# A change to a kernel

A Trainium2 kernel in raw Bass. Each change is traced through the code before it is run; then its result is given, and at the end why.

## The inputs

The reference program's inputs, by name, type and shape:

~~~text
x: float32 [8, 256, 256]
cond_64: float32 [8, 64]
fside_16xSxS_0: float32 [16, 256, 256]
mask_BxS_bk0: bool [8, 256]
L0_cond_wt: float32 [8, 256]
L0_cond_wg: float32 [8, 64]
L0_cond_w_gate: float32 [8, 256, 128]
L0_cond_w_up: float32 [8, 256, 128]
L0_cond_w_down: float32 [8, 128, 256]
L0_cond_sw_gate: float32 [256, 256]
L0_cond_sw_up: float32 [256, 256]
L0_cond_sw_down: float32 [256, 256]
L0_ffn_Wg: float32 [256, 8]
L0_ffn_bg: float32 [8]
L0_ffn_W1: float32 [8, 256, 512]
L0_ffn_b1: float32 [8, 512]
L0_ffn_W2: float32 [8, 512, 256]
L0_ffn_b2: float32 [8, 256]
L1_cond_g_in: float32 [256]
L1_cond_null_attn_bias: float32 [16]
L1_cond_Wq: float32 [256, 1024]
L1_cond_Wkv: float32 [256, 128]
L1_cond_Wo: float32 [1024, 256]
L1_cond_g_out: float32 [256]
L1_ffn_gate_w: float32 [16, 256]
L1_ffn_expert_bias: float32 [16]
L1_ffn_w1: float32 [16, 128, 256]
L1_ffn_b1: float32 [16, 128]
L1_ffn_w2: float32 [16, 256, 128]
L1_ffn_b2: float32 [16, 256]
L1_ffn_w3: float32 [16, 128, 256]
L1_ffn_b3: float32 [16, 128]
L1_ffn_sw1: float32 [256, 256]
L1_ffn_sb1: float32 [256]
L1_ffn_sw2: float32 [256, 256]
L1_ffn_sb2: float32 [256]
L1_ffn_sw3: float32 [256, 256]
L1_ffn_sb3: float32 [256]
~~~

## The kernel

This version passes the check below. Parts that the changes do not touch are left out, as marked.

~~~python
from contextlib import ExitStack
import concourse.bass as bass
from concourse import mybir
F32 = mybir.dt.float32
F16 = mybir.dt.float16
I32 = mybir.dt.int32
U32 = mybir.dt.uint32
U8 = mybir.dt.uint8
ALU = mybir.AluOpType
ACT = mybir.ActivationFunctionType
AX_X = mybir.AxisListType.X
P = 128
BATCH, SEQ, DIM = 8, 256, 256
# ... lines 14 to 19 left out
PAIR = 2
DEEP = 3
ROWS_DEEP = 2 * PAIR * DEEP
HEADS, DH = 16, 64
QT = SEQ // P
KEYS0, KEYS1 = 1 + P, 1 + SEQ
# ... lines 26 to 29 left out
KEYS = KEYS0 + KEYS1
# ... lines 31 to 39 left out
ZROW = DIM + 8
# ... lines 41 to 47 left out
def wait(eng, sem, value):
    if not isinstance(value, int) or value > 0:
        eng.wait_ge(sem, value)
def steps(eng, n, body, lead, lag, first=RING, by=RING):
# ... lines 52 to 60 left out
def one(ap, i):
    return ap[:, bass.ds(i, 1), :].rearrange("p o n -> p (o n)")
# ... lines 63 to 73 left out
        self.before = list(ring.count)
# ... lines 75 to 77 left out
        self.after = list(ring.count)
class Stage:
    def __init__(self, sem, name, experts, src, loads, eps):
        self.name, self.E, self.NT, self.src, self.loads, self.eps = name, experts, slot_tiles(experts), src, loads, eps
# ... lines 82 to 136 left out
class Attention:
    def __init__(self, sem, loads):
# ... lines 139 to 148 left out
        self.bias_ready = sem("c_bias_ready")
# ... lines 150 to 162 left out
        self.bm_ready = sem("c_bm_ready")
# ... lines 164 to 176 left out
def build(nc, io):
    ctx = ExitStack()
    with ctx:
# ... lines 180 to 189 left out
        x2 = sb("x2", [P, TT, DIM])
# ... lines 191 to 203 left out
        c_wq, c_wkv, c_vT, c_wo, c_bias = carve(region_ac, [2048, 256, SEQ, 2048, HEADS * KEYS])
# ... lines 205 to 207 left out
        c_bias = c_bias.rearrange("p (h n) -> p h n", h=HEADS)
        b_w1, b_w2, b_b1, b_b2 = carve(region_bd, [RING * 1024, 8192, 32, 2048])
        b_w1 = b_w1.rearrange("p (r n) -> p r n", r=RING)
        b_w2 = b_w2.rearrange("p (e k n) -> p e k n", e=8, k=4)
        b_b1 = b_b1.rearrange("p (e n) -> p e n", e=8)
        b_b2 = b_b2.rearrange("p (e n) -> p e n", e=8)
        d_w13, d_w2, d_s13, d_s2, d_b13, d_b2, d_sb13, c_kT, _, d_wr = carve(
            region_bd, [8192, 4096, 1024, 512, 32, 4096, 4, KEYS1 + 1, 2 * P, DEEP * PAIR * 2 * KD * P])
        c_x2b = d_w13[:, 6144:8192]
        d_w13 = d_w13.rearrange("p (e k n) -> p e k n", e=16, k=KD)
        d_w2 = d_w2.rearrange("p (e n) -> p e n", e=16)
        d_s13 = d_s13.rearrange("p (k n) -> p k n", k=KD)
        d_s2 = d_s2.rearrange("p (k n) -> p k n", k=2)
        d_b13 = d_b13.rearrange("p (j e) -> p j e", j=2)
        d_stage, d_tmp = carve(d_wr, [2 * 2 * QT * ZROW, 960])
        stage_zero = d_stage[:, 0:ZROW]
        stage_flat = d_stage
        d_stage = d_stage.rearrange("p (r c i n) -> p r c i n", r=2, c=2, i=QT)
        t_raw, t_key, t_tmp, t_oh, t_top, t_den, t_pos, t_dest, t_cmp, t_cnt, t_val, t_row = carve(
            d_tmp, [32, 32, 64, 64, 4, 4, 32, 8, 256, 64, 64, 64])
        t_dest = t_dest.bitcast(U32).rearrange("p (r n) -> p r n", r=2)
        d_wr = d_wr.rearrange("p (r n) -> p r n", r=DEEP * PAIR)
        c_x1, c_x2a = carve(d_b2, [8 * PIECE, 8 * PIECE])
        d_b2 = d_b2.rearrange("p (e n) -> p e n", e=16)
        d_free, d_hT, d_parts = carve(region_ac, [KD * TOKENS, 2 * CHUNKS * QUAD * P, KEPT * 2 * QUAD * P])
        rows, inner, ys, gat = carve(work, [ROWS_DEEP * DIM, 2560, RING * DIM, 2048])
        d_rows = rows[:, 0:ROWS * ZROW].rearrange("p (r n) -> p r n", r=ROWS)
        rows = rows.rearrange("p (r n) -> p r n", r=ROWS_DEEP)
        xr = rows[:, ROWS:ROWS + RING, :]
        sum_rows = rows[:, 0:2 * SUMMED, :].rearrange("p (t c) n -> p t c n", c=2)
        xrT = inner[:, 0:512]
        b_xT, b_hT = carve(inner, [512, 2048])
        xT, hT = carve(inner, [DEEP * PAIR * DIM, RING * PAIR * P])
        logitsT = hT.rearrange("p (r n) -> p r n", r=2)
        xT = xT.rearrange("p (r i k n) -> p r i k n", r=DEEP, i=PAIR, k=KD)
        hT = hT.rearrange("p (r i n) -> p r i n", r=RING, i=PAIR)
        b_xT = b_xT.rearrange("p (r k n) -> p r k n", r=2, k=KD)
        b_hT = b_hT.rearrange("p (r n) -> p r n", r=RING)
        xrT = xrT.rearrange("p (r k n) -> p r k n", r=2, k=KD)
        gat_flat = gat
        rt_a, rt_b = Route(carve, gat), Route(carve, inner[:, 512:2560])
        eq_tile = ys[:, 0:768].bitcast(F16)
        eq_row = work[:, 0:TT * P].bitcast(F16).rearrange("p (k n) -> p k n", k=2 * TT)
        ys = ys.rearrange("p (r n) -> p r n", r=RING)
        d_ys = gat.rearrange("p (r n) -> p r n", r=ROWS)
        gat = gat.rearrange("p (r c n) -> p r c n", r=RING, c=2)
        (c_xn, c_xnT, c_qr, c_bm, c_sc, c_p, c_nullo, c_oT, c_mp, c_small, c_gat, c_v, c_rec) = carve(
            work, [512, 1024, 512, 4 * KEYS, 2 * KEYS, 4 * KEYS, DIM, 3 * SEQ, KEYS, 24, 1024, 2 * QT * DH, 4])
        c_gat = c_gat.rearrange("p (r c n) -> p r c n", r=QT, c=2)
        c_xn = c_xn.rearrange("p (i n) -> p i n", i=QT)
        c_xnT = c_xnT.rearrange("p (o k n) -> p o k n", o=2, k=KD)
        c_qr = c_qr.rearrange("p (r n) -> p r n", r=2)
        c_v = c_v.rearrange("p (r j n) -> p r j n", r=2, j=QT)
        c_x1 = c_x1.rearrange("p (r b n q) -> p r b n q", r=2, b=4, q=32)
        c_x2 = [t.rearrange("p (r a n q) -> p r a n q", r=2, a=4, q=32)[:, r, :, :, :] for t in (c_x2a, c_x2b) for r in range(2)]
        c_bm = c_bm.rearrange("p (r n) -> p r n", r=4)
        c_sc = c_sc.rearrange("p (r n) -> p r n", r=2)
        c_p = c_p.rearrange("p (r o n) -> p r o n", r=2, o=2)
        c_oT = c_oT.rearrange("p (r n) -> p r n", r=3)
# ... lines 267 to 272 stand in the diff
        inv_c = sb("inv_c", [P, 2, 48])
        slot_u = sb("slot_u", [P, 2 * TT], U32)
        home_f = sb("home_f", [P, 48])
        gates = sb("gates", [P, 2, TT])
        len_te = slot_tiles(16) + 1
        tile_tab = sb("tile_tab", [1, 2, len_te], I32)
        tile_expert, tile_start = tile_tab[:, 0, :], tile_tab[:, 1, :]
        d_sel = sb("d_sel", [P, 2, TT])
        id_d = sb("id_d", [P, 2, TT])
        region_of = sb("region_of", [P, 16])
        tile_col = sb("tile_col", [P, 3])
        ramp = sb("ramp", [P, 20])
        d_hot = sb("d_hot", [P, 2, 80], F16)
        ident = sb("ident", [P, P])
        before16 = sb("before16", [P, P], F16)
        ones16 = sb("ones16", [P, P], F16)
        iota_p16 = sb("iota_p16", [P, P], F16)
        iota_t = sb("iota_t", [P, 48])
        iota_128 = sb("iota_128", [P, 48])
        token_id1 = sb("token_id1", [P, 2, TT])
        past_row = sb("past_row", [P, 48])
        rank8 = sb("rank8", [P, 16])
        not_first = sb("not_first", [P, 8, TT])
        ones_f = sb("ones_f", [P, P])
        a_wt = sb("a_wt", [P, KD, 8])
        b_wg = sb("b_wg", [P, KD, 8])
        b_bg = sb("b_bg", [P, 8])
        d_gw = sb("d_gw", [P, KD, 16])
        d_eb = sb("d_eb", [P, 16])
        condT = sb("condT", [64, BATCH])
        a_wgT = sb("a_wgT", [64, 8])
        cg = sb("cg", [64, BATCH, 8])
        lg_g = sb("lg_g", [P, BATCH, 8])
        g_in = sb("g_in", [P, KD])
        d_sb2 = sb("d_sb2", [P, DIM])
        g_out = sb("g_out", [P, DIM])
        nvb = sb("nvb", [P, DH])
        nv2 = sb("nv2", [P, 1])
        nk2 = sb("nk2", [P, 1])
        nullb = sb("nullb", [P, HEADS])
        mask8 = sb("mask8", [P, BATCH, SEQ], U8)
        in_stats = sb("in_stats", [P, QT, 6])
        in_mv = sb("in_mv", [P, QT, 2])
        in_rstd = sb("in_rstd", [P, QT])
        in_shift = sb("in_shift", [P, QT])
        out_stats = sb("out_stats", [P, QT, 6])
        out_mv = sb("out_mv", [P, QT, 2])
        out_rstd = sb("out_rstd", [P, QT])
        out_shift = sb("out_shift", [P, QT])
        minus_half = sb("minus_half", [P, QT])
        psX = ctx.enter_context(nc.psum_tensor("psX", [P, 512], F32))
        psH = ctx.enter_context(nc.psum_tensor("psH", [P, 2, 512], F32))
        psHT = ctx.enter_context(nc.psum_tensor("psHT", [P, 2, 512], F32))
        psS = (psH, psHT)
        route_raw, route_key, route_tmp = (psH[:, 0, a:a + 32] for a in (400, 432, 464))
        psY = ctx.enter_context(nc.psum_tensor("psY", [P, 512], F32))
        psL = ctx.enter_context(nc.psum_tensor("psL", [P, 512], F32))
        psM = ctx.enter_context(nc.psum_tensor("psM", [P, 512], F32))
# ... lines 331 to 348 left out
        def dram_tile(dram, t):
            return by_tile(dram)[bass.ds(t, 1), :, :].rearrange("o p d -> (o p) d")
# ... lines 351 to 375 left out
        def stage(name, experts, src, loads, eps):
            s = Stage(sem, name, experts, src, 16 * loads, eps)
# ... lines 378 to 397 left out
        fB = ffn("bf", B.NT, 512, 4, "gelu", st=B,
                 w_in=lambda j, k, r: b_w1[:, r, (k * 4 + j) * P:(k * 4 + j + 1) * P],
                 w_out=lambda j, e: b_w2[:, bass.ds(e, 1), j, :].rearrange("p o n -> p (o n)"),
                 b_in=lambda e: one(b_b1, e).unsqueeze(2).to_broadcast([P, 4, P]), b_out=lambda e: one(b_b2, e))
        fD = ffn("df", D.NT, 256, 1, "silu", st=D,
                 w_in=lambda j, k, t: d_wr[:, t % (DEEP * PAIR), k * 2 * P + j * P:k * 2 * P + (j + 1) * P],
                 w_out=lambda j, e: one(d_w2, e), b_in=lambda j, e: d_b13[:, j, bass.ds(e, 1)], b_out=lambda e: one(d_b2, e))
# ... lines 405 to 417 left out
        D.shared = shared("ds", D.tokT_ready, QUAD // QT, d_x_of, d_hT, d_parts, d_s13, d_s2, d_sb13)
# ... lines 419 to 422 left out
        fA.w_ring, fA.w_of = a_wr, lambda e: a_gu[:, bass.ds(e, 1), :, :].rearrange("p o k n -> p (o k n)")
        fD.w_ring, fD.w_of = d_wr, lambda e: d_w13[:, bass.ds(e, 1), :, :].rearrange("p o k n -> p (o k n)")
# ... lines 425 to 430 left out
        class Experts:
# ... lines 432 to 434 left out
            def fetch(self, s0, o):
                if live(s0, o, self.f.n):
                    self.eng.reg_load(self.registers[o % self.depth], tile_expert[0:1, bass.ds(s0 + o, 1)])
# ... lines 438 to 756 left out
        def load_broadcast(eng, dst, name, s):
            ap = dst.rearrange("p a n -> p (a n)") if dst.ndim == 3 else dst
# ... lines 759 to 816 left out
        def ask_w1(eng, experts, f, s0, o):
            experts.fetch(s0, o)
            e = experts.of(o)
            eng.dma_start(b_w1[:, o % RING, :], io["b_w1"][bass.ds(e, 1), :, :].rearrange("o p n -> (o p) n")
# ... lines 821 to 868 left out
        def dve_ffn_pairs(dve, f):
# ... lines 870 to 885 left out
            def results(p):
                n, stored = len(f.tiles(p)), f.st.slots_stored
                dve.wait_ge(f.y_mm, p + 1)
                if f.st is D:
                    dst = d_ys[:, PAIR * (p % RING):PAIR * (p % RING) + n, :]
# ... lines 891 to 893 left out
                else:
                    dst = ys[:, PAIR * (p % 2):PAIR * (p % 2) + n, :]
                    if p >= 2:
                        wait_dma(dve, stored, 0, p - 2)
                if f.b_out is None:
                    nc.vector.tensor_copy(dst, pair_y[p % 2][:, 0:n, :]).then_inc(f.y_out, 1)
                else:
                    for t in f.tiles(p):
                        i = t % PAIR
                        last = nc.vector.tensor_tensor(dst[:, i, :], pair_y[p % 2][:, i, :], f.b_out(experts.of(t)), ALU.add)
# ... lines 904 to 965 left out
        def dve_second_choice(dve, st, first):
# ... lines 967 to 973 left out
            v.tensor_tensor(sc, lg, w1[:, part].unsqueeze(2).to_broadcast([P, m, E]), ALU.subtract).then_inc(st.exp_wanted, 1)
        def dve_route(dve, st):
# ... lines 976 to 1013 left out
            done(v.tensor_tensor(base_e, end_e, nt_e, ALU.subtract))
# ... lines 1015 to 1024 left out
            done(v.tensor_tensor(slot_f, slot_f, st.rt.row_f, ALU.subtract))
# ... lines 1026 to 1088 left out
        def pool_gather_rows(pool, st, first, last):
# ... lines 1090 to 1094 left out
            for t in range(first, last):
# ... lines 1096 to 1100 left out
                pool.indirect_dma_start(out=slot_rows(f, t), out_offset=None, in_=st.src,
                                        in_offset=bass.IndirectOffsetOnAxis(ap=inv[:, t:t + 1], axis=0)).then_inc(landed, 16)
        def pool_scatter_rows(pool, st, t):
# ... lines 1104 to 1106 left out
            pool.indirect_dma_start(out=st.pair_dram, out_offset=bass.IndirectOffsetOnAxis(ap=home[:, t:t + 1], axis=0),
                                    in_=ys[:, t % RING, :], in_offset=None).then_inc(st.slots_stored.sems[t % RING], 16)
        def pool_scatter_results(pool, st):
            f = st.ffn
            for t in range(st.NT):
# ... lines 1112 to 1114 left out
                pool.indirect_dma_start(out=st.pair_dram, out_offset=bass.IndirectOffsetOnAxis(ap=home[:, t:t + 1], axis=0),
                                        in_=d_ys[:, t % ROWS, :], in_offset=None).then_inc(st.slots_stored.sems[t % ROWS], 16)
        def sp_load_rows(sp, st):
# ... lines 1118 to 1121 left out
            for t in range(f.n):
# ... lines 1123 to 1128 left out
                sp.dma_start(d_rows[:, t % ROWS, :], d_in[bass.ds(row, P), :]).then_inc(f.loaded.sems[t % ROWS], 16)
# ... lines 1130 to 1154 left out
        def pool_gather_results(pool, st):
            pool.wait_ge(st.routed, st.all_routed)
            wait_dmas(pool, st.slots_stored)
            for t in range(TT):
                if t >= RING:
                    pool.wait_ge(st.combined, t - RING + 1)
                for c in range(2):
                    pool.indirect_dma_start(out=gat[:, t % RING, c, :], out_offset=None, in_=st.slot_dram,
                                            in_offset=bass.IndirectOffsetOnAxis(ap=slot_u[:, c * TT + t:c * TT + t + 1], axis=0)
                                            ).then_inc(st.gathered.sems[t % RING], 16)
        def pair_rows(st, t):
            pairs = st.pair_dram[0:PAIRS, :].rearrange("(c t p) d -> t p c d", c=2, p=P)
            return pairs[bass.ds(t, 1), :, :, :].rearrange("o p c d -> (o p) c d")
# ... lines 1168 to 1178 left out
        C = Attention(sem, 16 * 5)
        first_pair = Use(tokens_stored, 1)
        C.blocks_stored = Use(RingOf((tokens_stored, 0, 2)), NPAIR * BATCH)
        C.blocks_loaded = Use(RingOf((tokens_stored, 2, 4)), NPAIR * BATCH)
# ... lines 1183 to 1196 left out
        def pe_scores(pe, p, j, b):
# ... lines 1198 to 1201 left out
            for i, (a, z) in enumerate(((0, KEYS0), (KEYS0, KEYS))):
# ... lines 1203 to 1323 left out
                    pe_z_counts(pe, b - 2, route_key)
                if j == 7 and last:
                    pe_z_turn(pe, b - 1)
                if j == 5 and not last:
                    pe_kv(pe, b + 1, 1 - odd)
                if j == 7 and not last:
                    pe_v_turn(pe, b + 1)
                over = (j + 3) // NPAIR
                if not (last and over):
                    pe_queries(pe, p + 3, (j + 3) % NPAIR, (odd + over) % 2, b + over)
                if j == 4 and not last:
                    pe_rows(pe, b + 1)
                if s >= 1 and j != 5:
                    pe_out(pe, s - 1, (s - 1) % NPAIR, (s - 1) // NPAIR)
        def batches(eng, batch):
            for b in range(BATCH):
                batch(eng, b, b % 2, b == 0, b == BATCH - 1)
        def pe_attention(pe):
            pe_null(pe)
            pe_keep_clock(pe, 64)
            pe_rows(pe, 0)
            pe_kv(pe, 0, 0)
            pe_queries(pe, 0, 0, 0, 0)
            pe_queries(pe, 1, 1, 0, 0)
            pe_v_turn(pe, 0)
            pe_scores(pe, 0, 0, 0)
            pe_queries(pe, 2, 2, 0, 0)
            batches(pe, pe_batch)
            pairs = NPAIR * BATCH
            for j in range(NPAIR - LAG, NPAIR):
                pe_sum(pe, pairs - NPAIR + j, j, BATCH - 1)
                if j == NPAIR - LAG:
                    pe_z_logits(pe, BATCH - 2, psX)
                pe_out(pe, pairs - NPAIR + j - 1, j - 1, BATCH - 1)
            pe_out(pe, pairs - 1, NPAIR - 1, BATCH - 1)
        def act_rowsT(act, b, odd):
            act.wait_ge(C.xn_turned, b + 1)
            wait(act, C.kv_mm, b - 1)
            for k in range(KD):
                nc.scalar.activation(c_xnT[:, odd, k, :], rows_x[:, k, :, :].rearrange("p i n -> p (i n)"), ACT.Identity,
                                     scale=g_in[:, k:k + 1]).then_inc(C.xnT_ready, 1)
        def act_normal_rows(act, b):
            act.wait_ge(C.in_shifted, b + 1)
            wait(act, C.xn_turned, b)
            for i in range(QT):
                nc.scalar.activation(c_xn[:, i, :], one(x2[:, :, :], 2 * b + i), ACT.Identity, scale=in_rstd[:, i:i + 1],
                                     bias=in_shift[:, i:i + 1]).then_inc(C.xn_ready, 1)
        def act_out(act, b):
            act.wait_ge(C.out_shifted, b + 1)
            for i in range(QT):
                row = one(acc[:, :, :], 2 * b + i)
                nc.scalar.activation(row, row, ACT.Identity, scale=out_rstd[:, i:i + 1], bias=out_shift[:, i:i + 1]).then_inc(C.z_step, 1)
        def act_kv(act, b):
            act.wait_ge(C.kv_mm, b + 1)
            wait(act, C.s_mm, 8 * b)
            for half in (slice(0, DH), slice(DH, P)):
                nc.scalar.copy(c_kT[half, 1:KEYS1].rearrange("p (i b k) -> p i b k", i=QT, b=4),
                               keys_values_x[0:DH, :].rearrange("p (i k b) -> p i b k", i=QT, b=4)).then_inc(C.kvT_ready, 1)
# ... lines 1382 to 1390 stand in the diff
            wait(act, C.s_mm, k - 1)
            nc.scalar.mul(c_qr[:, j % 2, :], psY[:, 0:SEQ], -(float(DH) ** -0.5)).then_inc(C.qr_ready, 1)
        def act_exp(act, p, j, o):
            act.wait_ge(C.score_ready, 2 * p + ORDER.index(o) + 1)
            wait(act, C.blocks_turned, 3 * (p - 2) + ORDER.index(o) + 1)
            for i, (a, z) in enumerate(((0, KEYS0), (KEYS0, KEYS))):
                nc.scalar.activation(c_p[:, j % 2, o, a:z], c_sc[:, o, a:z], ACT.Exp, scale=-1.0,
                                     bias=c_min[:, o, i:i + 1], accum_out=c_sum[:, j % 2, o, i:i + 1]
                                     ).then_inc(C.p_ready, 1)
        def act_load_d(act, p):
            if p < 8:
                act.dma_start(d_w2[:, 2 * p:2 * p + 2, :], io["d_w2"][:, 2 * p:2 * p + 2, :]).then_inc(D.weights_loaded, 16)
            elif p < 12:
                dst, name = ((d_s13, "d_s13"), (d_s2, "d_s2"), (d_sb13, "d_sb13"), (d_b13, "d_b13"))[p - 8]
                act.dma_start(dst, io[name]).then_inc(D.weights_loaded, 16)
        def act_load_pairs(act, b):
            wait(act, B.combined, 2 * b)
            for i in range(QT):
                act.dma_start(c_gat[:, i, :, :], pair_rows(B, 2 * b + i)).then_inc(C.pairs_loaded, 16)
        def act_zT(act, b):
            act.wait_ge(D.tok_turned, b + 1)
            nc.scalar.copy(acc[:, QT * b:QT * b + QT, :].rearrange("p i n -> p (i n)"), psX[:, :]).then_inc(D.tokT_ready, 1)
        def act_dispatch_end(act):
            sh = D.shared
            act_shared_keep(act, sh, 0)
            act_zT(act, BATCH - 1)
            act_shared_keep(act, sh, 1)
            act_shared_keep(act, sh, 2)
            act.wait_ge(D.exp_wanted, 1)
            nc.scalar.activation(d_sel[:, :, :], d_sel[:, :, :], ACT.Sigmoid).then_inc(D.exp_done, 1)
            nc.scalar.activation(in_mv[:, :, 0], in_mv[:, :, 0], ACT.Silu).then_inc(D.exp_done, 1)
            act_shared_keep(act, sh, 3)
        def act_batch(act, b, odd, first, last):
            for j in range(NPAIR):
                p = 8 * b + j
# ... lines 1426 to 1449 stand in the diff
            nc.scalar.activation(a_wgT[:, :], a_wgT[:, :], ACT.Exp)
            act_normal_rows(act, 0)
            act_rowsT(act, 0, 0)
            act_kv(act, 0)
            act_mask(act, 0)
            act_queries(act, 0, 0)
            act_queries(act, 1, 1)
            act_queries(act, 2, 2)
            for o in ORDER:
                act_exp(act, 0, 0, o)
            batches(act, act_batch)
            act_out(act, BATCH - 1)
        def dve_first_batch(dve):
            for i, landed in enumerate((first_pair.sems[0], C.pairs_loaded)):
                row = x2[:, i, :]
                dve.wait_ge(landed, first_pair.after[0] if i == 0 else 16)
                nc.vector.scalar_tensor_tensor(out=row, in0=c_gat[:, i, 0, :], scalar=gates[:, 0, i:i + 1], in1=row,
                                               op0=ALU.mult, op1=ALU.add).then_inc(B.combine_step, 1)
                dve.wait_ge(B.combine_step, i + 1)
                nc.vector.scalar_tensor_tensor(out=row, in0=c_gat[:, i, 1, :], scalar=gates[:, 1, i:i + 1], in1=row,
                                               op0=ALU.mult, op1=ALU.add).then_inc(B.combined, 1)
                dve.wait_ge(B.combined, i + 1)
                nc.vector.bn_stats(in_stats[:, i, :], row).then_inc(C.row_step, 1)
        def dve_row_stats(dve, b):
            for i in range(QT):
                nc.vector.bn_stats(in_stats[:, i, :], one(x2[:, :, :], 2 * b + i)).then_inc(C.row_step, 1)
        def dve_row_moments(dve, b):
            wait(dve, C.in_shifted, b)
            for i in range(QT):
                nc.vector.bn_aggr(in_mv[:, i, :], in_stats[:, i, :]).then_inc(C.row_step, 1)
        def dve_row_variances(dve, b):
            dve.wait_ge(C.row_step, 4 * b + 4)
            wait(dve, C.xn_ready, 2 * b)
            nc.vector.tensor_scalar(in_rstd[:, :], in_mv[:, :, 1:2].rearrange("p i o -> p (i o)"), LN_EPS, None, ALU.add
                                    ).then_inc(C.var_done, 1)
        def dve_v(dve, b):
            dve.wait_ge(C.v_turned, b + 1)
            wait(dve, C.pv_mm, 8 * (b - 1))
            nc.vector.scalar_tensor_tensor(out=c_v[:, b % 2, :, :], in0=values_x, scalar=1.0,
                                           in1=nvb[:, :].unsqueeze(1).to_broadcast([P, QT, DH]), op0=ALU.mult, op1=ALU.subtract
                                           ).then_inc(C.v_ready, 1)
        def dve_scores_wait(dve, p):
            dve.wait_ge(C.s_mm, p + 1)
            dve.wait_ge(C.bm_ready, 2 * p + 2)
        def dve_scores(dve, p, j, o):
            if p > 0:
                dve.wait_ge(C.p_ready, 4 * (p - 1) + 2 * ORDER.index(o) + 2)
            for i, (a, z) in enumerate(((0, KEYS0), (KEYS0, KEYS))):
                last = nc.vector.tensor_tensor_reduce(c_sc[:, o, a:z], psS[j % 2][:, o, a:z], c_bm[:, 2 * (j % 2) + o, a:z], 1.0, -LOWEST,
                                                      ALU.add, ALU.min, c_min[:, o, i:i + 1])
            last.then_inc(C.score_ready, 1)
        def dve_sums(dve, p, j):
            dve.wait_ge(C.p_ready, 4 * p + 4)
            wait(dve, C.blocks_turned, 3 * p)
            nc.vector.reciprocal(c_rec, c_sum[:, j % 2, :, :].rearrange("p o i -> p i o")).then_inc(C.rec_done, 1)
        def dve_recs(dve, p):
            dve.wait_ge(C.rec_done, p + 1)
            for i in range(QT):
# ... lines 1508 to 1614 left out
        def dve_tables(dve):
# ... lines 1616 to 1620 left out
            settling(v.tensor_tensor(c_e, psM[:, 32:48], region_of[:, :], ALU.subtract))
# ... lines 1622 to 1633 left out
            settling(v.tensor_tensor(st, end, nt, ALU.subtract))
# ... lines 1635 to 1648 left out
            v.tensor_copy(tile_tab[0:1, :, 0:48], psL[0:1, 0:96].rearrange("p (j a) -> p j a", j=2)).then_inc(D.routed, 1)
            own, first, keep, dump = home_f[:, :], t_row[:, 0:48], inv_c[:, 0, :], inv_c[:, 1, :]
            settling(v.tensor_scalar(own, psL[:, 48:96], tile_col[:, 0:1], None, ALU.add))
            dve_settled(dve)
            settling(v.tensor_tensor(first, own, psL[:, 96:144], ALU.is_ge))
            settling(v.tensor_tensor(keep, own, psL[:, 144:192], ALU.is_lt))
            dve_settled(dve)
            settling(v.tensor_tensor(keep, keep, first, ALU.mult))
            dve_settled(dve)
            v.scalar_tensor_tensor(out=dump, in0=keep, scalar=0.0, in1=past_row[:, :], op0=ALU.is_equal, op1=ALU.mult
                                   ).then_inc(D.routed, 1)
            dve.wait_ge(D.routed, 2)
        def dve_gates_d(dve):
            v, den = nc.vector, home_f[:, 0:TT]
            dve.wait_ge(D.exp_done, 1)
            settling(v.tensor_tensor(den, d_sel[:, 0, :], d_sel[:, 1, :], ALU.add))
            dve_settled(dve)
            settling(v.tensor_scalar(den, den, D.eps, None, ALU.add))
            dve_settled(dve)
            settling(v.reciprocal(den, den))
            dve_settled(dve)
            settling(v.tensor_tensor(gates[:, :, :], d_sel[:, :, :], den.unsqueeze(1).to_broadcast([P, 2, TT]), ALU.mult))
            dve_settled(dve)
        def dve_dispatch(dve, b, j, last):
            if j == 1 and b >= 3:
                dve_dest(dve, b - 3, route_key)
                dve_counted(dve, b - 3)
            if j == 3 and b >= 2:
                dve_key(dve, b - 2, route_raw, in_psum)
                dve_best(dve, b - 2, 0, in_psum)
            if j == 5 and b >= 2:
                dve_onehot(dve, b - 2, 0, in_psum)
                dve_best(dve, b - 2, 1, in_psum)
            if j == (5 if last else 7) and b >= 2:
                dve_onehot(dve, b - 2, 1, in_psum)
                dve_chosen(dve, b - 2, in_psum)
            if j == 7 and last:
                dve_dest(dve, b - 2, route_key)
                dve_counted(dve, b - 2)
        def dve_batch(dve, b, odd, first, last):
            for j in range(NPAIR):
                p = 8 * b + j
                s = p - LAG
                more = not (last and j == NPAIR - 1)
                dve_blocks(dve, p, j, ORDER[0])
                if j == 0 and not first:
                    dve_v(dve, b)
                if more:
                    dve_scores_wait(dve, p + 1)
                    dve_scores(dve, p + 1, j + 1, ORDER[0])
                if s >= 0:
                    dve_o(dve, s, s % NPAIR)
                dve_blocks(dve, p, j, ORDER[1])
                dve_sums(dve, p, j)
                dve_recs(dve, p)
                if j == 5 and not first:
                    dve_out_raw(dve, b - 1)
# ... lines 1706 to 1712 stand in the diff
                    dve_row_moments(dve, b + 1)
                    dve_row_variances(dve, b + 1)
                if j == 5 and not first:
                    dve.wait_ge(C.out_raw, 2 * b)
                    dve_out_stats(dve, b - 1)
                    dve.wait_ge(C.out_step, 4 * b - 2)
                    dve_out_moments(dve, b - 1)
                    dve_out_variances(dve, b - 1)
        def dve_attention(dve):
            dve.wait_ge(fB.y_out, B.NT)
            for a in (0, KEYS1):
                nc.vector.tensor_copy(c_kT[:, a:a + 1], nk2[:, :]).then_inc(C.kT_fixed, 1)
            dve.wait_ge(C.kT_fixed, 2)
            dve.wait_ge(x_loaded, 16)
            dve_first_batch(dve)
            dve.wait_ge(C.row_step, 2)
            dve_row_moments(dve, 0)
            dve_row_variances(dve, 0)
            settling(nc.vector.tensor_scalar(d_hot[:, 0, 0:16], region_of[:, :], 1.0 / P, None, ALU.mult))
            dve.wait_ge(C.null_mm, 1)
            nc.vector.tensor_copy(c_nullo, psM[:, 0:DIM]).then_inc(C.null_mm, 1)
            dve.wait_ge(C.null_mm, 2)
            dve_v(dve, 0)
            dve_scores_wait(dve, 0)
            for o in ORDER:
                dve_scores(dve, 0, 0, o)
            batches(dve, dve_batch)
            for j in range(NPAIR - LAG, NPAIR):
                dve_o(dve, NPAIR * (BATCH - 1) + j, j)
            dve_key(dve, BATCH - 2, psX, in_sbuf)
            dve_out_raw(dve, BATCH - 1)
            dve.wait_ge(C.out_raw, 2 * BATCH)
            dve_out_stats(dve, BATCH - 1)
            dve.wait_ge(C.out_step, 4 * BATCH - 2)
            dve_out_moments(dve, BATCH - 1)
            dve_out_variances(dve, BATCH - 1)
            for c in range(2):
                dve_best(dve, BATCH - 2, c, in_sbuf)
                dve_onehot(dve, BATCH - 2, c, in_sbuf)
            dve_chosen(dve, BATCH - 2, in_sbuf)
            dve_dest(dve, BATCH - 2, psM)
            dve_counted(dve, BATCH - 2)
            dve_key(dve, BATCH - 1, psL, in_sbuf)
            for c in range(2):
                dve_best(dve, BATCH - 1, c, in_sbuf)
                dve_onehot(dve, BATCH - 1, c, in_sbuf)
            dve_chosen(dve, BATCH - 1, in_sbuf)
            dve_dest(dve, BATCH - 1, psM)
            dve_tables(dve)
            dve_gates_d(dve)
        def pool_bm(pool, b, p, j, o):
# ... lines 1764 to 1770 stand in the diff
            else:
                pool.wait_ge(C.weighted, 4 * b - 4 + h)
            if h > 0 and h % 2 == 0:
                pool.wait_ge(B.combine_step, 2 * b + h // 2)
        def pool_pairs(pool, b, h):
            if h > 0:
                i, c = divmod(h - 1, 2)
                row = one(x2[:, :, :], 2 * b + i)
                pool.tensor_tensor(row, row, c_gat[:, i, c, :], ALU.add).then_inc(B.combined if c else B.combine_step, 1)
            if h < 2 * QT:
                i, c = divmod(h, 2)
                result, gate = c_gat[:, i, c, :], gates[:, c, bass.ds(2 * b + i, 1)]
                pool.tensor_tensor(result, result, gate.to_broadcast([P, DIM]), ALU.mult).then_inc(C.weighted, 1)
        deviations = [0]
        def pool_deviated(pool):
            deviations[0] += 2
            pool.wait_ge(C.rstd_done, deviations[0])
        def pool_row_rstd(pool, b):
            pool.wait_ge(C.var_done, b + 1)
            pool.tensor_tensor(in_rstd[:, :], in_rstd[:, :], minus_half[:, 0:QT], ALU.pow).then_inc(C.rstd_done, 1)
            pool.tensor_scalar(in_shift[:, :], in_mv[:, :, 0:1].rearrange("p i o -> p (i o)"), -1.0, None, ALU.mult).then_inc(C.rstd_done, 1)
            pool_deviated(pool)
            pool.tensor_tensor(in_shift[:, :], in_shift[:, :], in_rstd[:, :], ALU.mult).then_inc(C.in_shifted, 1)
        def pool_add_bias(pool, b):
            for i in range(QT):
                row = one(x2[:, :, :], 2 * b + i)
                pool.tensor_tensor(row, row, d_sb2[:, :], ALU.add).then_inc(C.x_biased, 1)
        def pool_out_rstd(pool, b):
            pool.wait_ge(C.out_var, b + 1)
            pool.tensor_tensor(out_rstd[:, :], out_rstd[:, :], minus_half[:, 0:QT], ALU.pow).then_inc(C.rstd_done, 1)
            pool.tensor_scalar(out_shift[:, :], out_mv[:, :, 0:1].rearrange("p i o -> p (i o)"), -1.0, None, ALU.mult).then_inc(C.rstd_done, 1)
            pool_deviated(pool)
            pool.tensor_tensor(out_shift[:, :], out_shift[:, :], out_rstd[:, :], ALU.mult).then_inc(C.out_shifted, 1)
        def pool_z(pool, b):
            if b == 0:
                pool.wait_ge(D.zeroed, 16)
            if b >= 2:
                for n in range(QT):
                    wait_dma(pool, D.dispatched, 4 * (b - 2), n)
            for i in range(QT):
                pool.tensor_tensor(d_stage[:, b % 2, 0, i, 0:DIM], acc[:, 2 * b + i, :], g_out[:, :], ALU.mult).then_inc(D.token_ready, 1)
        def pool_z_again(pool, b):
            if b >= 2:
                for n in range(QT, 2 * QT):
                    wait_dma(pool, D.dispatched, 4 * (b - 2), n)
            pool.wait_ge(D.token_ready, 4 * b + 2)
            pool.tensor_copy(d_stage[:, b % 2, 1, :, 0:DIM], d_stage[:, b % 2, 0, :, 0:DIM]).then_inc(D.token_ready, 1)
            pool.tensor_copy(d_stage[:, b % 2, :, :, DIM:DIM + 1].rearrange("p c i o -> p c (i o)"), id_d[:, :, 2 * b:2 * b + 2]
                             ).then_inc(D.token_ready, 1)
        def pool_dispatch(pool, b, n):
            if n == 0:
                pool.wait_ge(D.dest_ready, b + 1)
                pool.wait_ge(D.token_ready, 4 * b + 4)
            if n == 0 and b == 0:
                pool.wait_ge(D.zeroed, 16)
            c, i = divmod(n, QT)
            pool.indirect_dma_start(out=d_in, out_offset=bass.IndirectOffsetOnAxis(ap=t_dest[:, b % 2, n:n + 1], axis=0),
                                    in_=d_stage[:, b % 2, c, i, :], in_offset=None).then_inc(D.dispatched.sems[n], 16)
        def pool_batch(pool, b, odd, first, last):
            for j in range(NPAIR):
# ... lines 1831 to 1846 stand in the diff
                    if j in (4, 5) and b >= 3:
                        pool_dispatch(pool, b - 3, 2 * (j - 4) + n)
                    if j == 6 and n == 1 and not first:
                        pool_out_rstd(pool, b - 1)
                    if j == 7 and n == 1 and not first:
                        pool.wait_ge(C.z_step, 2 * b)
                        pool_z(pool, b - 1)
                    if j == 7 and n == 1 and not first:
                        pool_z_again(pool, b - 1)
                    if j == 7 and n == 1 and last:
                        for m in range(2 * QT):
                            pool_dispatch(pool, b - 2, m)
        def pool_biases(pool, t):
            n = t - RING - 20
            if n == 0:
                pool.wait_ge(C.loaded, C.loads)
            if n in (0, 1):
                a = (0, KEYS - 1)[n]
                pool.tensor_copy(c_bias[:, :, a:a + 1].rearrange("p h o -> p (h o)"), nullb[:, :]).then_inc(C.bias_ready, 1)
            elif n in (2, 4):
                a = (1, KEYS0 + P)[(n - 2) // 2]
                own = c_bias[:, :, a:a + P].rearrange("p h (b k) -> p h b k", b=4)
                pool.affine_select(out=own, in_=own, compare_op=ALU.is_ge, fill=-HIDDEN_KEY, base=0,
                                   pattern=[[0, HEADS], [-1, 4], [-4, 32]], channel_multiplier=1).then_inc(C.bias_ready, 1)
# ... lines 1871 to 1879 stand in the diff
                    pool_bm(pool, 0, p, p, o)
            batches(pool, pool_batch)
            pool_out_rstd(pool, BATCH - 1)
            pool.wait_ge(C.z_step, 2 * BATCH)
            pool_z(pool, BATCH - 1)
            pool_z_again(pool, BATCH - 1)
            for b in (BATCH - 2, BATCH - 1):
                for n in range(2 * QT):
                    pool_dispatch(pool, b, n)
        def sp_first_pairs(sp):
            for landed, i in ((first_pair.sems[0], 0), (C.pairs_loaded, 1)):
                sp.dma_start(c_gat[:, i, :, :], pair_rows(B, i)).then_inc(landed, 16)
        def sp_pairs(sp, b):
            wait(sp, B.combined, 2 * b)
            for i in range(QT):
                sp.dma_start(c_gat[:, i, :, :], pair_rows(B, 2 * b + i)).then_inc(C.pairs_loaded, 16)
        def sp_clear_rows(sp):
            sp.wait_ge(C.bias_ready, 5)
            first_rows = d_in.rearrange("(e s) n -> e s n", e=16)[:, 0:P, :].rearrange("e p n -> p e n")
            sp.dma_start(first_rows, stage_zero.unsqueeze(1).to_broadcast([P, 16, ZROW])).then_inc(D.zeroed, 16)
        def sp_store_blocks(sp, p):
            r = p % 4
            sp.wait_ge(C.blocks_turned, 3 * p + 3)
            if p >= 4:
                wait_dma(sp, C.blocks_loaded, 0, p - 4)
            sp.dma_start(blocks_dram[r].rearrange("a (k b) m -> (a k) (b m)", b=4), c_x1[:, p % 2, :, :, :].rearrange("p b n q -> p (b n q)")
                         ).then_inc(C.blocks_stored.sems[p % 2], 16)
        def sp_load_blocks(sp, p):
            r = p % 4
            wait_dma(sp, C.blocks_stored, 0, p)
            wait(sp, C.o_ready, p - 3)
            if p >= 2:
                wait_dma(sp, C.blocks_loaded, 0, p - 2)
            sp.dma_start(c_x2[p % 4].rearrange("p a n q -> p a (n q)"), blocks_dram[r].rearrange("a s m -> s a m")
                         ).then_inc(C.blocks_loaded.sems[p % 2], 16)
        def sp_attention(sp):
            wait_dmas(sp, B.slots_stored)
            sp_first_pairs(sp)
            sp_pairs(sp, 1)
            sp.wait_ge(fB.y_out, B.NT)
            sp_clear_rows(sp)
            sp.dma_start(d_w13[:, 0:12, :, :], io["d_w13"][:, 0:12, :, :]).then_inc(D.weights_loaded, 16)
            pairs = NPAIR * BATCH
            for p in range(pairs):
                sp_store_blocks(sp, p)
                if p >= 1:
                    sp_load_blocks(sp, p - 1)
            sp_load_blocks(sp, pairs - 1)
            sp.wait_ge(C.o_ready, pairs)
            sp.wait_ge(D.weights_loaded, D.loads)
            sp.dma_start(d_w13[:, 12:16, :, :], io["d_w13"][:, 12:16, :, :]).then_inc(D.weights_loaded, 16)
            load_broadcast(sp, d_b2, "d_b2", D.weights_loaded)
        def weighted(st, c, u, t, dst, base):
            return nc.vector.scalar_tensor_tensor(out=dst, in0=gat[:, u, c, :], scalar=gates[:, c, t:t + 1], in1=base,
                                                  op0=ALU.mult, op1=ALU.add)
        block = ctx.enter_context(nc.Block())
        out_stored = Use(tokens_stored, TT)
        first = [(a_wt, "a_wt"), (condT, "condT"), (a_wgT, "a_wgT")]
        small = [(b_wg, "b_wg"), (d_gw, "d_gw"), (g_in, "g_in"),
                 (nv2, "nv2"), (nk2, "nk2")]
        spread = [(b_bg, "b_bg"), (d_eb, "d_eb"), (g_out, "g_out"), (d_sb2, "d_sb2"), (nvb, "nvb"), (nullb, "nullb"), (mask8, "mask")]
        def load_all(eng, pairs, s):
            for dst, name in pairs:
                eng.dma_start(dst[:], io[name]).then_inc(s, 16)
        @block.sync
        def _(sp):
# ... lines 1946 to 1949 left out
            for dst, name in ((a_sgu, "a_sgu"), (a_sdown, "a_sdown"), (a_gu, "a_gu"), (a_down, "a_down")):
                sp.dma_start(dst, io[name]).then_inc(A.weights_loaded, 16)
            load_all(sp, small, consts_loaded)
            for dst, name in spread:
                load_broadcast(sp, dst[:], name, consts_loaded)
# ... lines 1955 to 1964 left out
            for n, (dst, name) in enumerate(((c_wq, "c_wq"), (c_wkv, "c_wkv"), (c_wo, "c_wo"))):
                sp.wait_ge(fB.turned, 2 * RING + 2 * n)
                sp.dma_start(dst, io[name]).then_inc(C.loaded, 16)
            bias = io["fside"].rearrange("h (i p) j -> i p h j", p=P)
            sp.dma_start(c_bias[:, :, 1:KEYS0], bias[0, :, :, 0:P]).then_inc(C.loaded, 16)
            sp.wait_ge(fB.turned, 4 * RING)
            sp.dma_start(c_bias[:, :, KEYS0:KEYS - 1], bias[1]).then_inc(C.loaded, 16)
# ... lines 1972 to 2144 left out
def layout(inputs):
# ... lines 2146 to 2180 left out
    o["mask"] = i["mask_BxS_bk0"].reshape(8, 2, 32, 4).transpose(0, 1, 3, 2).reshape(1, -1)
# ... lines 2182 to 2205 left out
~~~

## The check

Each version is built for the chip and then run in the instruction-level simulator with its race detector on. The run must end, and the outputs must be finite and agree with the reference within bounds. A version can fail by a data race, a semaphore race, a deadlock, NaN or inf, wrong values, a read of memory that it has not written, or a refusal by the build. The simulator fills memory that was never written with NaN and refuses most reads of bytes that still belong to an earlier tile.

## Change 1, to the kernel above

~~~diff
--- before.py
+++ after.py
@@ -267,6 +267,7 @@
         c_min = c_small[:, 0:4].rearrange("p (o i) -> p o i", o=2)
         c_sum = c_small[:, 4:12].rearrange("p (r o i) -> p r o i", r=2, o=2)
         c_rec = c_rec.rearrange("p (i o) -> p i o", i=QT)
+        c_mp = (c_mp, d_tmp[:, 240:240 + KEYS])
         oh16 = sb("oh16", [P, 256], F16)
         inv = sb("inv", [P, 48], U32)
         home = sb("home", [P, 48], U32)
@@ -1382,9 +1383,9 @@
             wait(act, C.v_turned, b)
             nc.scalar.copy(c_vT[DH:P, :], keys_values_x[DH:P, :]).then_inc(C.kvT_ready, 1)
         def act_mask(act, b):
-            wait(act, C.bm_ready, 16 * b)
-            m = mask8[:, bass.ds(b, 1), :].rearrange("p o n -> p (o n)")
-            for dst, src in ((c_mp[:, 1:KEYS0], m[:, 0:P]), (c_mp[:, KEYS0:KEYS - 1], m)):
+            wait(act, C.bm_ready, 16 * (b - 1))
+            m, mask = mask8[:, bass.ds(b, 1), :].rearrange("p o n -> p (o n)"), c_mp[b % 2]
+            for dst, src in ((mask[:, 1:KEYS0], m[:, 0:P]), (mask[:, KEYS0:KEYS - 1], m)):
                 nc.scalar.activation(dst, src, ACT.Copy, scale=-HIDDEN_KEY, bias=HIDDEN_KEY).then_inc(C.mask_ready, 1)
         def act_queries(act, k, j):
             act.wait_ge(C.qr_mm, k + 1)
@@ -1426,24 +1427,25 @@
                 more = not (last and j == NPAIR - 1)
                 if more:
                     act_exp(act, p + 1, j + 1, ORDER[0])
+                if j == 2 and b >= 2:
+                    act_zT(act, b - 2)
                 if not (last and j + 3 >= NPAIR):
                     act_queries(act, p + 3, j + 3)
                 if j == 7 and not first:
                     act_out(act, b - 1)
-                if j == 2 and b >= 2:
-                    act_zT(act, b - 2)
                 if more:
                     act_exp(act, p + 1, j + 1, ORDER[1])
                 if j == 4 and not last:
                     act_rowsT(act, b + 1, 1 - odd)
+                if j == (3 if first else 2) and not last:
+                    act_normal_rows(act, b + 1)
                 if j == 3 and not last:
-                    act_normal_rows(act, b + 1)
+                    act_mask(act, b + 1)
                 act_load_d(act, p)
                 if j == 4 and b + 2 < BATCH:
                     act_load_pairs(act, b + 2)
                 if j == 5 and not last:
                     act_kv(act, b + 1)
-                    act_mask(act, b + 1)
                 if j == 7 and last:
                     act_zT(act, b - 1)
         def act_attention(act):
@@ -1706,7 +1708,7 @@
                 dve_dispatch(dve, b, j, last)
                 if more:
                     dve_scores(dve, p + 1, j + 1, ORDER[1])
-                if j == 2 and not last:
+                if j == (2 if first else 1) and not last:
                     dve.wait_ge(B.combined, 2 * b + 4)
                     dve_row_stats(dve, b + 1)
                     dve.wait_ge(C.row_step, 4 * b + 6)
@@ -1764,7 +1766,7 @@
             if j == 0 and o == ORDER[0]:
                 pool.wait_ge(C.mask_ready, 2 * b + 2)
             wait(pool, C.score_ready, 2 * p + ORDER.index(o) - 3)
-            pool.tensor_tensor(c_bm[:, 2 * (j % 2) + o, :], c_mp, c_bias[:, 2 * j + o, :], ALU.subtract).then_inc(C.bm_ready, 1)
+            pool.tensor_tensor(c_bm[:, 2 * (j % 2) + o, :], c_mp[b % 2], c_bias[:, 2 * j + o, :], ALU.subtract).then_inc(C.bm_ready, 1)
         def pool_pairs_wait(pool, b, h):
             if h == 0:
                 pool.wait_ge(C.pairs_loaded, 32 * b + 16)
@@ -1831,16 +1833,18 @@
                 p = 8 * b + j
                 over = (j + 2) // NPAIR
                 for n, o in enumerate(ORDER):
-                    h = 2 * j + n
-                    if h <= 2 * QT and not last:
-                        pool_pairs_wait(pool, b + 1, h)
+                    early = j == 6 and b + 2 < BATCH
+                    h = 2 * j + n - 12 if early else 2 * j + n if first else 2 * j + n + 2
+                    due = early or (h <= 2 * QT and not last)
+                    if due:
+                        pool_pairs_wait(pool, b + 2 if early else b + 1, h)
                     if j == 4 and n == 0:
                         pool.wait_ge(C.xn_ready, 2 * b + 2)
                     if not (last and over):
                         pool_bm(pool, b + over, p + 2, (j + 2) % NPAIR, o)
-                    if h <= 2 * QT and not last:
-                        pool_pairs(pool, b + 1, h)
-                    if j == 3 and n == 0 and not last:
+                    if due:
+                        pool_pairs(pool, b + 2 if early else b + 1, h)
+                    if (j, n) == ((3, 0) if first else (2, 1)) and not last:
                         pool_row_rstd(pool, b + 1)
                     if j == 4 and n == 0:
                         pool_add_bias(pool, b)
@@ -1871,9 +1875,10 @@
             elif n == 6:
                 pool.memset(stage_flat, 0.0).then_inc(C.bias_ready, 1)
         def pool_attention(pool):
-            for a in (0, KEYS - 1):
-                pool.memset(c_mp[:, a:a + 1], 0.0).then_inc(C.bias_ready, 1)
-            pool.wait_ge(C.bias_ready, 7)
+            for mask in c_mp:
+                for a in (0, KEYS - 1):
+                    pool.memset(mask[:, a:a + 1], 0.0).then_inc(C.bias_ready, 1)
+            pool.wait_ge(C.bias_ready, 9)
             pool_row_rstd(pool, 0)
             for p in range(2):
                 for o in ORDER:
~~~

### Trace

1. Hunks in diff order:
   - `c_mp` becomes a pair; the second half is `d_tmp[:, 240:240 + KEYS]`.
   - `act_mask` writes `c_mp[b % 2]` and waits for `bm_ready` 16*(b-1) instead of 16*b.
   - `act_batch`: `act_zT` precedes `act_queries`; `act_normal_rows(b+1)` moves to j=2 except in the first batch; `act_mask(b+1)` moves from j=5 to j=3.
   - `dve_batch`: stats of b+1 move to j=1 except in the first batch.
   - `pool_bm` reads `c_mp[b % 2]`.
   - `pool_batch`: pair steps h=0,1 of batch b+2 run at j=6; row rstd moves to (2,1).
   - `pool_attention`: four memsets, `bias_ready` wait 9.

2. Space of the second mask. `KEYS` = 129+257 = 386, so it covers `d_tmp` columns 240 to 626 of 960. The t_ carve takes 32+32+64+64+4+4+32+8 = 240 before `t_cmp`. The mask therefore lies on `t_cmp` (240–496), `t_cnt` (496–560), `t_val` (560–624) and two columns of `t_row`. It misses `t_dest`, `t_pos`, `t_oh` and the rest below 240, assuming carve packs without gaps.

3. Who else owns those bytes earlier? `d_wr` starts at 8192+4096+1024+512+32+4096+4+258+256 = 18470 of `region_bd`; `d_stage` takes 2*2*2*264 = 2112, so the mask starts at 20822. Stage B, with RING=4 (gat 2048 = 4*2*256), ends at 4096+8192+32+2048 = 14368. No B weight reaches it, and `stage_flat` ends at 20582.

4. Who uses `t_cmp`, `t_cnt`, `t_val`, `t_row` while the mask lives? The printed use is `t_row[:, 0:48]` in `dve_tables`. The bodies of `dve_best` and `dve_onehot`, running from b=2, and of `dve_dest` and `dve_counted`, running from b=3, are left out. `dve_tables` follows the last `dve_scores`, which waited `bm_ready` 2p+2 for every p; hence every pool read of the mask is complete, and each such read had waited `mask_ready`. The printed use is ordered; the unseen ones cannot be settled.

5. First write of the mask. Pool memsets columns 0 and 385 of both; ScalarE writes 1:129 and 129:385. Together that is all 386 columns, with no overlap. Pool's five earlier `bias_ready` increments (n = 0, 1, 2, 4, 6) plus four make 9, matching the new wait. `sp_clear_rows` waits for 5, and the five come before the memsets on the Pool queue.

6. Reuse of a mask buffer. Mask b+1 overwrites the buffer of b-1. At batch b the wait is 16*b, meaning batches 0 to b-1 have all 16 biases made. For b=0 there is no wait, and buffer 1 has no reader yet. For b=1, count 16 frees buffer 0; for b=6, count 96 frees buffer 1 of batch 5. Pool finishes batch b-1's sixteenth at its j=5, so ScalarE at j=3 of batch b cannot starve. Pool needs mask b+1 at j=6, `mask_ready` 2(b+1)+2, later than j=3. No hazard.

7. Pair schedule by hand.
   - b=0: batch 1 h=0,1 at j=0; 2,3 at j=1; 4 at (2,0); j=6 gives batch 2 h=0,1.
   - b=1: h=2,3 at j=0; 4 at (1,0); h=5 is not due; j=6 gives batch 3 h=0,1.
   - b=5: j=6 gives batch 7 h=0,1. b=6: h=2,3,4 at j=0,1; at j=6, h=14 is not due. b=7: nothing.
   Every batch gets 0 to 4 once, in the same order. The waits `weighted` 4b-4+h and `combine_step` 2b+h//2 name the batch passed in. Batch 2, h=2: four earlier `combine_step` increments, h=1 makes 5, and the wait is 5. That agrees.

8. Is `c_gat` loaded by the early j=6? `act_load_pairs(b+2)` is at ScalarE j=4, after `combined` 2(b+2), which Pool reaches at (1,0), or (2,0) in the first batch. `pairs_loaded` is 16 from the i = 1 load of `sp_first_pairs` plus 32 per later batch, so 32(b+2)+16 requires both loads in full. The Trainium skill's DMA page says only the full count of a transfer means its data landed; both in-flight loads are covered by this total. Load after last read, read after load: ordered.

9. Could Pool at (6,0) hang there? ScalarE j=4 needs scores of 8b+5, whose biases Pool made at j=3. It does not need Pool's j=6.

10. DVE at j=1 waits `combined` 2b+4, from Pool (1,0). Pool's preceding `pool_bm(8b+3)` waits `score_ready` 2(8b+3)-3 = 16b+3, the first score of 8b+1, issued at DVE's previous step. DVE then does moments after `in_shifted` b+1 and variances after `row_step` 4(b+1)+4 and `xn_ready` 2(b+1). So `in_mv` and `in_rstd` are free when overwritten.

11. Pool's rstd at (2,1) needs `var_done` b+2 from DVE j=1. The bias before it waits `score_ready` 16b+6, all scores through 8b+2, also DVE j=1. DVE j=2 needs biases of 8b+3, made at Pool (1,1). ScalarE's `act_normal_rows(b+1)` at j=2 waits `in_shifted` b+2, from Pool (2,1). DVE j=1 needs exps of 8b+1 only, from ScalarE j=0. No cycle appears. In the first batch DVE j=2, Pool (3,0) and ScalarE j=3 keep the earlier places.

12. Overwrites by the moved rows: `c_xn` is guarded by `wait(act, C.xn_turned, b)` with b+1. `in_shift` of b+1 is written only after `var_done`, behind DVE's `xn_ready` wait. x2 row b+1 is read after the chain combined, stats, `in_shifted`; `pool_add_bias(b)` touches another batch.

13. `act_zT(b-2)` now precedes queries of 8b+5. Could `tok_turned` depend on those queries? The hidden regular `pe_z_turn` line is not printed; the visible last-batch one stands before `pe_queries` in a step. Its overwrite of `acc` follows `act_exp(8b+3)`, thus biases of Pool (1,1), after `pool_z(b-2)` at Pool's previous j=7. The Trainium skill's GPSIMD page warns that consecutive Pool instructions are no barrier between cores; here `bm_ready` is an all-core completion and each core runs its shares in order, so the earlier read is complete.

14. The same warning on Pool to Pool: the split pair steps keep the `weighted` and `combine_step` waits, and the memset columns are waited for by 9. Pool's operands remain SBUF fp32 on all partitions, legal for Pool.

15. Weighing: no printed line fails. The riskiest new access is mask 1 over the table scratch, closed for `dve_tables` by `dve.wait_ge(C.bm_ready, 2 * p + 2)`, with the unseen routing bodies as residue. The forecast is a pass; a fault, if any, would be a data race or corruption of that scratch.

Verdict before the run: it passes the check (chance of passing: 77 in 100).

### Result

The version passed the check.

## Why change 1 passed

A near version failed with a data race:

~~~text
RaceCondition: Single-core race (core 0)
READ(x2) without proper synchronization with prior op WRITE(x2) which is Pool instruction #224, but this READ is only synchronized with Pool instructions through #222.
Prior Instruction I-4749 :  PL TensorTensor out=[dt.float32@x2_set+1280:[[4096, 128], [1, 256]]] in=[dt.float32@x2_set+1280:[[4096, 128], [1, 256]], dt.float32@work_set+7854:[[8752, 128], [1, 256]]] op=AluOpType.add  update:S[b_combine_step]++1
[cut]
~~~

From that version to this one:

~~~diff
--- before.py
+++ after.py
@@ -1834,5 +1834,5 @@
                 over = (j + 2) // NPAIR
                 for n, o in enumerate(ORDER):
-                    early = j >= 6 and b + 2 < BATCH
+                    early = j == 6 and b + 2 < BATCH
                     h = 2 * j + n - 12 if early else 2 * j + n if first else 2 * j + n + 2
                     due = early or (h <= 2 * QT and not last)
~~~

The schedule splits each later batch's five Pool steps: h = 0, 1 run one batch early, h = 2, 3, 4 follow at j = 0 and (1,0). `early = j == 6` gives `2 * j + n - 12` = 0, 1, and `2 * j + n + 2` resumes at 2, so batches 1 to 7 get each step once. The waits `4 * b - 4 + h` and `2 * b + h // 2` are thresholds that assume exactly this.

With `j >= 6`, j = 7 also yields h = 2, 3, and the next batch repeats them. For batch 2 that adds one extra increment to `B.combined`, one to `B.combine_step` and two to `C.weighted`, so later waits on these semaphores can pass too soon. The message fits: x2 offset 1280 is row 5 (1280/256), batch 2, i = 1; work offset 7854 is `c_gat` at 7342 plus 512, so c = 0. That is the h = 3 add, which increments `combine_step`.

The reader is not named. Likely it is a repeated or following Pool step, or the statistics read on VectorE. For example, h = 4 waits for `combine_step` 6, which the first h = 3 already meets. Repeating steps would also add products twice. The rule comes from the code's counts; the ordering failure from the message.

On a chip. No chip run of this version is shown, and a pass in the simulator leaves that open.

The trace in hindsight. Step 7 decided it: it ran h through b = 0, 1, 5 and 6 and matched the count 5 for batch 2. Its "Every batch gets 0 to 4 once" is too wide: batch 0 is combined by `dve_first_batch`, so it holds for batches 1 to 7. The other sums recount correctly, among them 240, 20822, 14368, 9 and 96. Steps 4 and 13 rested on left-out routing and `pe_z_turn` lines. The pass settles those for the simulator's run only: no race on the table scratch and no hang from the earlier `act_zT`. Step 15 ranked the scratch as riskiest, while the near version broke in the pair schedule that step 7 had closed.

To carry over. When steps of a pipelined loop move into an earlier iteration, list the step indices produced by both branches and check each runs exactly once per batch, since a repeat makes later counted thresholds on the semaphores it increments pass early.
